# A change to a kernel

A Trainium2 kernel in Tile for eight cores. Each change is traced through the code before it is run; then its result is given, and at the end why.

## The inputs

From the reference program:

~~~python
kernel_name = 'mk_recurrent_d1_jaxref_r8_442af5'
~~~

The reference program's inputs, by name, type and shape, before any split over the cores:

~~~text
L0_attn_x: bfloat16 [2, 1024, 512]
L0_attn_Wq: bfloat16 [512, 512]
L0_attn_Wkv: bfloat16 [512, 256]
L0_attn_Wo: bfloat16 [512, 512]
L0_attn_bo: bfloat16 [512]
L0_ffn_gate_w: bfloat16 [1376, 512]
L0_ffn_up_w: bfloat16 [1376, 512]
L0_ffn_down_w: bfloat16 [512, 1376]
L0_ffn_gate_a: bfloat16 [16, 512]
L0_ffn_gate_b: bfloat16 [1376, 16]
L0_ffn_up_a: bfloat16 [16, 512]
L0_ffn_up_b: bfloat16 [1376, 16]
L0_ffn_down_a: bfloat16 [16, 1376]
L0_ffn_down_b: bfloat16 [512, 16]
~~~

## The kernel

This version passes the check below.

~~~python
from contextlib import ExitStack
import concourse.bass as bass
import concourse.tile as tile
from concourse import mybir
from concourse.libnrt import PhysicalAddress, get_dma_mask_from_physical, logical_to_physical_core_id
BF = mybir.dt.bfloat16
F16 = mybir.dt.float16
F32 = mybir.dt.float32
ALU = mybir.AluOpType
ACTF = mybir.ActivationFunctionType
AX = mybir.AxisListType
PSUM = bass.MemoryType.PSUM
D = 512
HID = 1376
SH = HID // 8
RANK = 16
NT = 11
SBW = 2 * 4 * SH + NT * 64
SHIFT = 152.0
EPS = 1e-5
GROUPS = [list(range(8))]
def input_shard_spec():
    return {}
def hw(t):
    return 128 if t < 10 else HID - 1280
def kernel(tc: tile.TileContext, ins: dict, outs: list) -> None:
    nc = tc.nc
    ins = {k: v[:] for k, v in ins.items()}
    x = ins["L0_attn_x"]
    out = outs[0][:]
    pid = nc.partition_id()
    c = pid % 4
    b = pid // 4
    with (
        tc.tile_pool(name="const", bufs=1) as cp,
        tc.tile_pool(name="work", bufs=2) as wp,
        tc.tile_pool(name="pp", bufs=8) as pp,
        tc.tile_pool(name="ps_s", bufs=3, space=PSUM) as ps_s,
        tc.tile_pool(name="ps_a", bufs=1, space=PSUM) as ps_a,
        tc.tile_pool(name="ps_m", bufs=1, space=PSUM) as ps_m,
        tc.manual_schedule(),
    ):
        ve, ac, gp, pe = nc.vector, nc.scalar, nc.gpsimd, nc.tensor
        xown = cp.tile([128, 2, 512], BF, name="xown")
        xv = x.rearrange("b (t i f) d -> b f i t d", t=2, i=128, f=4)
        nc.sync.dma_start(out=xown[:, 0, :], in_=xv[bass.ds(b, 1), bass.ds(c, 1), :, 0, :])
        ac.dma_start(out=xown[:, 1, :], in_=xv[bass.ds(b, 1), bass.ds(c, 1), :, 1, :])
        wkv = cp.tile([128, 4, 256], BF, name="wkv")
        nc.sync.dma_start(out=wkv[:], in_=ins["L0_attn_Wkv"].rearrange("(k p) n -> p k n", p=128))
        wq = cp.tile([128, 4, 512], BF, name="wq")
        gub = cp.tile([86, 2, 2, 16], BF, name="gub")
        gua = cp.tile([112, 2, 2, 512], BF, name="gua")
        dwa = cp.tile([80, HID], BF, name="dwa")
        db = cp.tile([64, 16], BF, name="db")
        ones_f = cp.tile([128, 128], F32, name="ones_f")
        zz = cp.tile([128, 512], BF, name="zz")
        ve.memset(ones_f[:], 1.0)
        ve.memset(zz[:], 0.0)
        ve.memset(gua[64:96, :, :, :], 0.0)
        wo = cp.tile([128, 4, 512], BF, name="wo")
        bo = cp.tile([1, 512], BF, name="bo")
        def fsl(n):
            return ins[n][bass.ds(pid * SH, SH), :].rearrange("(f p) d -> p f d", p=86)
        for a, n in enumerate(("gate", "up")):
            nc.sync.dma_start(out=gub[:, a, :, :], in_=fsl(f"L0_ffn_{n}_b"))
        nc.sync.dma_start(out=wq[:], in_=ins["L0_attn_Wq"].rearrange("(k p) n -> p k n", p=128))
        for a, n in enumerate(("gate", "up")):
            nc.sync.dma_start(out=gua[0:86, a, :, :], in_=fsl(f"L0_ffn_{n}_w"))
            nc.sync.dma_start(out=gua[96:112, a, :, :], in_=ins[f"L0_ffn_{n}_a"].unsqueeze(1).to_broadcast([16, 2, 512]))
        nc.sync.dma_start(out=db[:], in_=ins["L0_ffn_down_b"][bass.ds(pid * 64, 64), :])
        for f in range(2):
            for r0, r1, src in (
                (0, 64, ins["L0_ffn_down_w"][bass.ds(pid * 64, 64), :]),
                (64, 80, ins["L0_ffn_down_a"]),
            ):
                nc.sync.dma_start(
                    out=dwa[r0:r1, f * 688 : f * 688 + 688].rearrange("p (r s) -> p r s", r=8),
                    in_=src.rearrange("p (r f s) -> f p r s", r=8, f=2)[f],
                )
        ident_f = cp.tile([128, 128], F32, name="ident_f")
        id16 = cp.tile([128, 128], F16, name="id16")
        idb = cp.tile([128, 128], BF, name="idb")
        rgu = cp.tile([112, 2, 2, 86], BF, name="rgu")
        rdn = cp.tile([80, 64], BF, name="rdn")
        onec = cp.tile([128, 1], BF, name="onec")
        gsend = cp.tile([128, 4, 4, 4], BF, name="gsend")
        onesb = cp.tile([1, 128], BF, name="onesb")
        epst = cp.tile([128, 1], F32, name="epst")
        rowi = cp.tile([128, 1], F32, name="rowi")
        mrow = cp.tile([128, 4, 32], F32, name="mrow")
        ve.memset(epst[:], EPS)
        gp.affine_select(
            out=ident_f[:], in_=ones_f[:], pattern=[[-1, 128]], compare_op=ALU.is_equal,
            fill=0.0, base=0, channel_multiplier=1,
        )
        for g in range(4):
            gp.iota(
                rowi[32 * g : 32 * g + 32, :], pattern=[[0, 1]], base=0, channel_multiplier=1,
                allow_small_or_imprecise_dtypes=True,
            )
        for g in range(4):
            gp.iota(
                mrow[32 * g : 32 * g + 32, :, :], pattern=[[1, 4], [4, 32]], base=-g, channel_multiplier=-4,
                allow_small_or_imprecise_dtypes=True,
            )
        ve.memset(rgu[64:96, :, :, :], 0.0)
        wkvv = wkv[:].rearrange("p k (h g a e) -> p k h g a e", h=2, g=4, a=2)
        wk2 = cp.tile([128, 4, 4, 2, 16], BF, name="wk2")
        wv2 = cp.tile([128, 4, 2, 4, 16], BF, name="wv2")
        wq2 = cp.tile([128, 4, 4, 4, 2, 16], BF, name="wq2")
        wqv = wq[:].rearrange("p k (g h r e) -> p k h r g e", g=4, h=2, r=4)
        vaug = cp.tile([128, 2, 8, 4, 32], F16, name="vaug")
        vz = vaug[:].rearrange("p b j g e -> p (b j g) e")
        gp.memset(vz[:, :, 16:32], 0.0)
        gp.memset(vz[:, :, 16:17], 1.0)
        tab = cp.tile([128, 2, 5], F32, name="tab")
        sel = cp.tile([128, 2, 5], F32, name="sel")
        tiny = cp.tile([128, 1], F32, name="tiny")
        m4 = cp.tile([128, 4, 32], BF, name="m4")
        mask = cp.tile([128, 32], BF, name="mask")
        selv = cp.tile([128, 64], F16, name="selv")
        own, nown, e16, qb, qm = ([sel[:, h, i : i + 1] for h in range(2)] for i in range(5))
        half = (b, 1 - b)
        xnT = cp.tile([128, 4, 256], F16, name="xnT")
        kT = [[cp.tile([128, 4, 128], F16, name=f"kT{h}{q}") for q in range(2)] for h in range(2)]
        qT = [[cp.tile([128, 4, 128], F16, name=f"qT{h}{t}") for t in range(2)] for h in range(2)]
        stats = cp.tile([128, 2, 6], F32, name="stats")
        mv = cp.tile([128, 2, 2], F32, name="mv")
        sd = cp.tile([128, 2], F32, name="sd")
        rs = cp.tile([128, 2], F32, name="rs")
        kb = cp.tile([128, 2], F32, name="kb")
        kvs = cp.tile([128, 2, 8, 32], F16, name="kvs")
        kraw = cp.tile([128, 8, 8, 32], F16, name="kraw")
        vraw = cp.tile([128, 8, 8, 32], F16, name="vraw")
        def busy(n, pool=ps_m, tag="m"):
            pz = pool.tile([128, 512], F32, name="pz", tag=tag)
            for _ in range(n):
                pe.matmul(pz[:], zz[:, 0:128], zz[:], start=True, stop=True)
        def place_wq():
            for h in range(2):
                for rep in range(4):
                    ve.tensor_copy(wq2[:, :, rep, :, bass.ds(half[h], 1), :].squeeze(3), wqv[:, :, h, rep])
        send = cp.tile([128, SBW], BF, name="send")
        wgu = cp.tile([128, 8, 2, 8, 86], BF, name="wgu")
        wdn = cp.tile([128, 8, NT, 64], BF, name="wdn")
        wguf = wgu[:].rearrange("p a f r s -> p a (f r s)")
        def prep_bt():
            pb = ps_s.tile([128, 4, 86], F32, name="mb", tag="S")
            for a in range(2):
                for f in range(2):
                    pe.matmul(
                        pb[96:112, 2 * a + f, :], gub[:, a, f, :], idb[0:86, 0:86], start=True, stop=True,
                        tile_position=(0, 96),
                    )
            ac.copy(rgu[96:112].rearrange("p a f s -> p (a f) s"), pb[96:112])
        def prep_bd():
            pb = ps_s.tile([128, 64], F32, name="mbd", tag="S")
            pe.matmul(pb[64:80], db[:], idb[0:64, 0:64], start=True, stop=True, tile_position=(0, 64))
            ac.copy(rdn[64:80], pb[64:80])
        def prep_gu(f):
            pw = ps_s.tile([128, 8, 128], F32, name="mw", tag="S")
            for a in range(2):
                for k in range(4):
                    pe.matmul(
                        pw[:, 4 * a + k, 0:86], gua[:, a, f, k * 128 : k * 128 + 128], rgu[:, a, f, :],
                        start=True, stop=True,
                    )
            ac.copy(
                send[:, 4 * SH * f : 4 * SH * (f + 1)].rearrange("p (a s) -> p a s", a=8), pw[:, :, 0:86]
            )
        def prep_dn():
            pd = ps_s.tile([128, 16, 64], F32, name="md", tag="S")
            for t in range(NT):
                m = hw(t)
                pe.matmul(pd[0:m, t, :], dwa[:, 128 * t : 128 * t + m], rdn[:], start=True, stop=True)
            ve.tensor_scalar(
                send[:, 8 * SH : SBW - 64], pd[:, 0:10].rearrange("p t d -> p (t d)"), 0.5, None, op0=ALU.mult
            )
            ve.tensor_scalar(send[0:96, SBW - 64 : SBW], pd[0:96, 10, :], 0.5, None, op0=ALU.mult)
        ve.tensor_copy(id16[:], ident_f[:])
        ve.tensor_copy(idb[:], ident_f[:])
        ve.tensor_copy(selv[:], id16[:, bass.ds(b * 64, 64)])
        for t in range(2):
            ve.bn_stats(stats[:, t, :], xown[:, t, :])
            ve.bn_aggr(mv[:, t, :], stats[:, t, :])
            ac.activation(sd[:, t : t + 1], mv[:, t, 1:2], ACTF.Sqrt, bias=epst[:])
        warm = cp.tile([128, 1], F32, name="warm")
        ac.activation(warm[:], sd[:, 1:2], ACTF.Exp, scale=-1.0)
        xns = []
        for t in range(2):
            ve.reciprocal(rs[:, t : t + 1], sd[:, t : t + 1])
            xn = wp.tile([128, 512], F16, name="xn")
            ve.tensor_scalar(
                xn[:], xown[:, t, :], mv[:, t, 0:1], rs[:, t : t + 1], op0=ALU.subtract, op1=ALU.mult
            )
            xns.append(xn)
        for h in range(2):
            ve.tensor_copy(wk2[:, :, :, bass.ds(half[h], 1), :].squeeze(3), wkvv[:, :, h, :, 0, :])
        pts = []
        busy(10)
        for t in range(2):
            pt = ps_s.tile([128, 4, 128], F16, name="mt", tag="S")
            for k in range(4):
                pe.transpose(pt[:, k, :], xns[t][:, k * 128 : k * 128 + 128], id16[:])
            pts.append(pt)
        ve.tensor_copy(xnT[:, :, 0:128], pts[0][:])
        ac.copy(xnT[:, :, 128:256], pts[1][:])
        for h in range(2):
            ve.tensor_copy(wv2[:, :, h, :, :], wkvv[:, :, h, :, 1, :])
        ve.tensor_copy(rgu[0:86].rearrange("p a f s -> p (a f) s"), idb[0:86, 0:86].unsqueeze(1).to_broadcast([86, 4, 86]))
        ve.tensor_copy(rdn[0:64], idb[0:64, 0:64])
        ve.memset(send[96:128, SBW - 64 : SBW], 0.0)
        prep_bt()
        busy(1)
        ve.tensor_scalar(tab[:, 0, 0:1], rowi[:], 16.0, None, op0=ALU.is_lt)
        ve.tensor_scalar(tab[:, 1, 0:1], rowi[:], 16.0, None, op0=ALU.is_ge)
        ve.tensor_scalar(tab[:, 0, 2:3], rowi[:], 16.0, None, op0=ALU.is_equal)
        ve.tensor_scalar(tab[:, 1, 2:3], rowi[:], 0.0, None, op0=ALU.is_equal)
        ve.tensor_scalar(tab[:, :, 1:2], tab[:, :, 0:1], -0.5, None, op0=ALU.mult)
        ve.tensor_scalar(tab[:, :, 3:4], tab[:, :, 2:3], -SHIFT, None, op0=ALU.mult)
        ve.tensor_scalar(tab[:, :, 4:5], tab[:, :, 2:3], -1.0, 1.0, op0=ALU.mult, op1=ALU.add)
        ve.tensor_scalar(tiny[:], tab[:, 0, 2:3], 2.0**-104, None, op0=ALU.mult)
        for h in range(2):
            ve.tensor_copy(sel[:, h : h + 1, :], tab[:, bass.ds(half[h], 1), :])
        place_wq()
        ve.tensor_scalar(m4[:], mrow[:], 0.0, None, op0=ALU.is_ge)
        ve.tensor_copy(mask[:].unsqueeze(1), m4[:, bass.ds(c, 1), :])
        ve.memset(onesb[:], 1.0)
        ve.memset(onec[:], 1.0)
        kf = kvs[:].rearrange("p a j s -> p a (j s)")
        pk = []
        for a, w in enumerate((wk2, wv2)):
            p_ = ps_s.tile([128, 256], F32, name="mk", tag="S")
            for k in range(4):
                pe.matmul(
                    p_[:], w[:, k].rearrange("p a b e -> p (a b e)"), xnT[:, k, :], start=k == 0, stop=k == 3,
                )
            pk.append(p_)
        ac.copy(kf[:, 0, :], pk[0][:])
        ac.copy(kf[:, 1, :], pk[1][:])
        qraw = cp.tile([128, 4, 128], F16, name="qraw")
        pqs = []
        def q_mm(t):
            if t == 0:
                pq = ps_a.tile([128, 4, 128], F32, name="mq0", tag="O")
            else:
                pq = ps_m.tile([128, 4, 128], F32, name="mq", tag="m")
            for rep in range(4):
                for k in range(4):
                    pe.matmul(
                        pq[:, rep, :], wq2[:, k, rep].rearrange("p g z e -> p (g z e)"),
                        xnT[:, k, 128 * t : 128 * t + 128], start=k == 0, stop=k == 3,
                    )
            if t == 0:
                ac.activation(qT[0][t][:], pq[:], ACTF.Identity, bias=qb[0], scale=qm[0])
                pqs.append(pq)
            else:
                ve.tensor_copy(qraw[:], pq[:])
        stack = ExitStack()
        cc = stack.enter_context(
            tc.collective(replica_groups=GROUPS, shared_outs=[kraw[:], vraw[:], wgu[:], wdn[:]], sems=6)
        )
        incs = [
            cc.remote_dma_broadcast_einops(
                dst[:], kvs[:, a], remote_sem=cc.sems[a], repeat="R p j s -> S p j R s"
            )
            for a, dst in enumerate((kraw, vraw))
        ]
        prep_gu(0)
        prep_bd()
        q_mm(0)
        prep_gu(1)
        pieces = ((0, 4, 8), (0, 0, 4), (1, 0, 8))
        for i, (f, a0, a1) in enumerate(pieces):
            o = 4 * SH * f
            incs.append(cc.remote_dma_broadcast_einops(
                wgu[:, a0:a1, f], send[:, o + 86 * a0 : o + 86 * a1].rearrange("p (a s) -> p a s", a=a1 - a0),
                remote_sem=cc.sems[2 + i], repeat="R p a s -> S p a R s",
            ))
        for a, dst in enumerate([kraw[:], vraw[:]] + [wgu[:, a0:a1, f] for f, a0, a1 in pieces]):
            cc.wait_inc(cc.sems[a], incs[a], acquire=[dst])
        def send_down():
            inc = cc.remote_dma_broadcast_einops(
                wdn[:], send[:, 8 * SH :].rearrange("p (t d) -> p t d", d=64),
                remote_sem=cc.sems[5], repeat="R p t d -> S p R t d",
            )
            cc.wait_inc(cc.sems[5], inc, acquire=[wdn[:]])
            stack.close()
        def k_recv(h, q):
            eng = gp if q or h else ve
            if q == 0 and h == 0:
                ve.tensor_scalar(kb[:, 0:1], kraw[:, 0, 0, 0:1], nown[0], e16[0], op0=ALU.mult, op1=ALU.add)
            eng.tensor_scalar(
                kT[h][q][:].rearrange("p j (c s) -> p j c s", c=4),
                kraw[:, 4 * q : 4 * q + 4, 4 * h : 4 * h + 4, :], own[h], kb[:, h : h + 1], op0=ALU.mult, op1=ALU.add,
            )
        def v_recv(q, pool=ps_m, tag="m"):
            pv = pool.tile([128, 2, 4, 64], F32, name="mvv", tag=tag)
            for h in range(2):
                for jj in range(4):
                    pe.matmul(
                        pv[:, h, jj, :], vraw[:, 4 * q + jj, 4 * h : 4 * h + 4, :].rearrange("p c s -> p (c s)"),
                        selv[:], start=True, stop=True,
                    )
            for h in range(2):
                ve.tensor_copy(
                    vaug[:, h, 4 * q : 4 * q + 4, :, 0:16], pv[:, h].rearrange("p j (g e) -> p j g e", g=4)
                )
        def load_rest():
            gp.memset(wo[:, :, 0:1], 0.0)
            gp.memset(bo[:, 0:1], 0.0)
            for gl in range(2):
                for h in range(2):
                    nc.sync.dma_start(
                        out=wo[64 * gl : 64 * gl + 64, 2 * h : 2 * h + 2, :],
                        in_=ins["L0_attn_Wo"].rearrange("(gp gl h p) d -> gl h p gp d", gp=2, gl=2, h=2, p=64)[gl, h],
                    )
            nc.sync.dma_start(out=bo[:], in_=ins["L0_attn_bo"].unsqueeze(0))
        pending, late, tailq = [], [], []
        hid = cp.tile([128, NT + 1, 256], BF, name="hid")
        g2 = cp.tile([128, 2, 512], F32, name="g2")
        gsum = cp.tile([1, 1], F32, name="gsum")
        gall = cp.tile([128, 8, 64], BF, name="gall")
        goodn = cp.tile([1, 1], mybir.dt.int32, name="goodn")
        ctxT = [cp.tile([128, 4, 128], BF, name=f"ctx{t}") for t in range(2)]
        def ffn_up():
            for t in range(NT):
                m = hw(t)
                pg = ps_m.tile([128, 2, 256], F32, name="mg", tag="m")
                for a in (1, 0):
                    for k in range(4):
                        pe.matmul(
                            pg[0:m, a, :],
                            wguf[:, 4 * a + k, 128 * t : 128 * t + m], xnT[:, k, :], start=k == 0, stop=k == 3,
                        )
                    if a == 1:
                        yield
                sb = wp.tile([128, 2, 256], F32, name="sb")
                ve.tensor_copy(sb[0:m], pg[0:m])
                def post(t=t, m=m, sb=sb):
                    th = wp.tile([128, 256], F32, name="th")
                    ac.activation(th[0:m], sb[0:m, 0, :], ACTF.Tanh, scale=0.5)
                    gu = wp.tile([128, 256], F32, name="gu")
                    gp.tensor_tensor(gu[0:m], sb[0:m, 0, :], sb[0:m, 1, :], op=ALU.mult)
                    late.append(lambda: ve.scalar_tensor_tensor(
                        hid[0:m, t, :], th[0:m], 1.0, gu[0:m], op0=ALU.add, op1=ALU.mult
                    ))
                pending.append(post)
                yield
        def ffn_down(t):
            pf = ps_m.tile([128, 512], F32, name="mf", tag="m")
            for u in range(NT):
                m = hw(u)
                pe.matmul(
                    pf[:].rearrange("p (r d) -> p r d", r=8),
                    hid[0:m, u, t * 128 : t * 128 + 128],
                    wdn[0:m, :, u, :],
                    start=u == 0, stop=u == NT - 1,
                )
                if u % 2 and u < 10 and (t, u) != (1, 5) or (t, u) == (1, 6):
                    yield
            if t == 1:
                th = wp.tile([128, 512], F32, name="th2")
                ac.activation(th[:], pf[:], ACTF.Tanh, scale=0.5)
                for q in range(2):
                    qs = slice(256 * q, 256 * q + 256)
                    tailq.append(lambda qs=qs: ve.scalar_tensor_tensor(
                        g2[:, 1, qs], th[:, qs], 1.0, pf[:, qs], op0=ALU.add, op1=ALU.mult
                    ))
                return
            sb = wp.tile([128, 512], F32, name="sb2")
            ve.tensor_copy(sb[:], pf[:])
            def post():
                th = wp.tile([128, 512], F32, name="th2")
                ac.activation(th[:], sb[:], ACTF.Tanh, scale=0.5)
                late.append(lambda: ve.scalar_tensor_tensor(
                    g2[:, t, :], th[:], 1.0, sb[:], op0=ALU.add, op1=ALU.mult
                ))
            pending.append(post)
            yield
        every = [[cp.tile([128, 8, 256], BF, name=f"every{t}{q}") for q in range(2)] for t in range(2)]
        y = [cp.tile([128, 512], F32, name=f"y{t}") for t in range(2)]
        mine = cp.tile([128, 2, 256], BF, name="mine")
        def wo_mm(t, us, first, last):
            if first:
                pos[t] = (ps_s if t else ps_m).tile([128, 512], F32, name="mo", tag="S" if t else "m")
                pe.matmul(pos[t][:], onesb[:], bo[:], start=True, stop=False)
            for u in us:
                pe.matmul(pos[t][:], ctxT[t][:, u, :], wo[:, u, :], start=False, stop=last and u == us[-1])
        pos = {}
        def to_rank0(cc, arm, t, q):
            me = arm.logical % 8
            root = logical_to_physical_core_id(arm.logical - me, arm.node_id_4)
            pa = PhysicalAddress.from_phys(root, node_id=arm.node_id_4)
            if me:
                cc.remote_dma(
                    every[t][q][:, me, :], every[t][q][:, 0, :], remote_sem=cc.sems[2 * t + q], pid=pa.pnc,
                    routing_id=pa.rid, dma_engine_mask=get_dma_mask_from_physical(arm.pa.phys, root),
                )
            else:
                n = sum(
                    bin(get_dma_mask_from_physical(logical_to_physical_core_id(arm.logical + r, arm.node_id_4), root)).count("1")
                    for r in range(1, 8)
                )
                if t == q == 0:
                    cc.wait_entry_barrier(synchronizes=[e[:] for es in every for e in es])
                cc.wait_inc(cc.sems[2 * t + q], n, acquire=[every[t][q][:, 1:8, :]])
        def store(t):
            for q in range(2):
                qs = slice(256 * q, 256 * q + 256)
                for bb in range(2):
                    (nc.sync if bb == 0 or t == 0 else nc.scalar).dma_start(
                        out=out[bb].rearrange("(t i c) d -> t i c d", t=2, i=128, c=4)[t][:, :, qs],
                        in_=every[t][q][:, 4 * bb : 4 * bb + 4, :],
                    )
        def half_out(t, q):
            qs = slice(256 * q, 256 * q + 256)
            while tailq and t == 1:
                tailq.pop(0)()
            ve.scalar_tensor_tensor(y[t][:, qs], pos[t][:, qs], 0.5, g2[:, t, qs], op0=ALU.mult, op1=ALU.mult)
            ve.tensor_tensor(every[t][q][:, 0, :], y[t][:, qs], xown[:, t, qs], op=ALU.add)
        tail = ExitStack()
        gather = []
        def finish(t):
            if t == 0:
                gather.append(tail.enter_context(tc.collective(
                    replica_groups=GROUPS, shared_outs=[e[:] for es in every for e in es] + [gall[:]], sems=5
                )))
            cc = gather[0]
            if t:
                ginc = cc.remote_dma_broadcast_einops(
                    gall[:], gsend[:].rearrange("p a b c -> p (a b c)"), remote_sem=cc.sems[4], repeat="R p f -> S p R f"
                )
            for q in range(2):
                half_out(t, q)
            for arm in tc.SwitchCoreId([mybir.EngineType.Pool]):
                for q in range(2):
                    to_rank0(cc, arm, t, q)
            if t:
                cc.wait_inc(cc.sems[4], ginc, acquire=[gall[:]])
                tail.close()
            store(t)
        def again(t):
            half_out(t, 0)
            half_out(t, 1)
            for q in range(2):
                ve.tensor_copy(mine[:, q, :], every[t][q][:, 0, :])
            with tc.collective(replica_groups=GROUPS, shared_outs=[e[:] for e in every[t]], sems=2) as cc:
                incs = [cc.remote_dma_broadcast_einops(
                    every[t][q][:], mine[:, q, :], remote_sem=cc.sems[q], repeat="R p f -> S p R f"
                ) for q in range(2)]
                for q in range(2):
                    cc.wait_inc(cc.sems[q], incs[q], acquire=[every[t][q][:]])
            store(t)
        def sets_of(t):
            d = 4 * t
            out = []
            for h in range(2):
                out += [[(h, d, 0, 0)], [(h, d + 1, 32, 0), (h, d + 3, 96, 384)]]
                if h == 0:
                    out.append([(0, d + 2, 64, 0), (1, d + 2, 64, 256)])
                out += [[(h, j, 0, 0)] for j in range(d)]
            return out
        sets = [(t, ps) for t in range(2) for ps in sets_of(t)]
        left = {(t, h): 4 + 4 * t for t in range(2) for h in range(2)}
        Os = {}
        def scores(st):
            t, ps = st
            S = [ps_s.tile([128, 2, 512], F32, name="S", tag="S") for _ in range(2)]
            for h, j, i0, c0 in ps:
                n = 128 - i0
                for g in range(4):
                    pe.matmul(
                        S[g // 2][:, g % 2, c0 : c0 + 4 * n].rearrange("p (r n) -> p r n", r=4),
                        kT[h][j // 4][32 * g : 32 * g + 32, j % 4, :],
                        qT[h][t][32 * g : 32 * g + 32, :, i0:128],
                        start=True, stop=True,
                    )
            return S
        def expo(st, S):
            P = pp.tile([128, 2, 512], BF, name="P")
            ac.activation(P[:], S[:], ACTF.Exp, scale=0.25)
            return P
        def masks(st, P, eng2):
            t, ps = st
            for u, (h, j, i0, c0) in enumerate(ps):
                n = 128 - i0
                if j >= 4 * t:
                    dv = P[:, :, c0 : c0 + 4 * n].rearrange("p g (r n) -> p g r n", r=4)[:, :, :, 0:32]
                    (eng2 if u else ve).tensor_tensor(
                        dv, dv, mask[:].unsqueeze(1).unsqueeze(1).to_broadcast([128, 2, 4, 32]), op=ALU.mult
                    )
        def pv(t, part, Ps, groups=range(4)):
            h, j, i0, c0 = part
            full = 4 + 4 * t
            if left[t, h] == full:
                Os[t, h] = ps_a.tile([128, 4, 128], F32, name="O", tag="O")
            O, n = Os[t, h], 128 - i0
            for g in groups:
                pe.matmul(
                    O[32 * g : 32 * g + 32, :, i0:128], vaug[:, h, j, g, :],
                    Ps[g // 2][:, g % 2, c0 : c0 + 4 * n].rearrange("p (r n) -> p r n", r=4),
                    start=left[t, h] == full, stop=left[t, h] == 1, tile_position=(0, 32 * g),
                )
            left[t, h] -= groups[-1] == 3
            return left[t, h] == 0
        def norm_copy(t, h):
            osb = wp.tile([128, 4, 128], BF, name="osb")
            if (t, h) == (1, 1):
                ac.activation(osb[:], Os[t, h][:], ACTF.Identity, bias=tiny[:])
            else:
                ve.tensor_scalar(osb[:], Os[t, h][:], tiny[:], None, op0=ALU.add)
            return t, h, osb
        def norm_sum(nm):
            t, h, osb = nm
            tp = ps_a.tile([128, 6, 128], BF, name="tp", tag="O")
            pt, pc = tp[:, 0:4], tp[:, 4:6]
            for r in range(4):
                pe.transpose(pt[:, r, :], osb[:, r, :], idb[:])
            R = wp.tile([128, 4, 4], F32, name="R")
            ptv = pt.rearrange("p r (g e) -> p r g e", g=4)
            ve.reciprocal(R[:], ptv[:, :, :, 16])
            return t, h, pc, ptv, R
        def norm_div(nm):
            t, h, pc, ptv, R = nm
            cq = wp.tile([128, 4, 4, 16], BF, name="cq")
            ve.tensor_tensor(
                cq[:].rearrange("p g r e -> p r g e"), ptv[:, :, :, 0:16],
                R[:].unsqueeze(3).to_broadcast([128, 4, 4, 16]), op=ALU.mult,
            )
            W = wp.tile([128, 4, 4], F32, name="W")
            gp.tensor_scalar(W[:], R[:], 2.0**-120, 2.0**102, op0=ALU.max, op1=ALU.min)
            gp.tensor_tensor(W[:], W[:], R[:], op=ALU.subtract)
            gp.tensor_scalar(gsend[:, 2 * t + h], W[:], 0.0, None, op0=ALU.is_equal)
            return t, h, cq, pc
        def norm_ctx(nm):
            t, h, cq, pc = nm
            for u in range(2):
                pe.transpose(pc[:, u, :], cq[:, 2 * u : 2 * u + 2].rearrange("p g r e -> p (g r e)"), idb[:])
            ve.tensor_copy(ctxT[t][:, 2 * h : 2 * h + 2, :], pc)
        def fill1():
            yield from ffn_up()
            yield from ffn_down(0)
            wo_mm(0, range(1), True, False)
            yield
            wo_mm(0, range(1, 4), False, True)
            s0 = wp.tile([128, 512], F32, name="s0")
            ve.tensor_copy(s0[:], pos[0][:])
            pos[0] = s0
            late.append(lambda: finish(0))
            yield
            yield from ffn_down(1)
        def exact():
            pos4 = cp.tile([128, 4], F32, name="pos4")
            cown = cp.tile([128, 1], F32, name="cown")
            later = cp.tile([128, 4, 4, 32], F32, name="later")
            gp.iota(pos4[:], pattern=[[1, 4]], base=0, channel_multiplier=0, allow_small_or_imprecise_dtypes=True)
            ve.tensor_copy(cown[:], pos4[:, bass.ds(c, 1)])
            gp.iota(
                later[:], pattern=[[128, 4], [1, 4], [4, 32]], base=0, channel_multiplier=-4,
                allow_small_or_imprecise_dtypes=True,
            )
            ve.tensor_scalar(later[:], later[:], cown[:], -1e30, op0=ALU.is_gt, op1=ALU.mult)
            lat = later[:].rearrange("p j f i -> p (j f i)")
            for t in range(2):
                w = 512 * (t + 1)
                for h in range(2):
                    cq = wp.tile([128, 4, 4, 16], BF, name="cq")
                    for g in range(4):
                        for r in range(4):
                            S = ps_s.tile([128, 1024], F32, name="Sx", tag="S")
                            for q in range(t + 1):
                                pe.matmul(
                                    S[:, 512 * q : 512 * q + 512], qT[h][t][32 * g : 32 * g + 32, r, :],
                                    kT[h][q][32 * g : 32 * g + 32].rearrange("p j n -> p (j n)"),
                                    start=True, stop=True,
                                )
                            ss = wp.tile([128, 1024], F32, name="ss")
                            if t:
                                ve.tensor_copy(ss[:, 0:512], S[:, 0:512])
                            ve.tensor_tensor(ss[:, w - 512 : w], S[:, w - 512 : w], lat, op=ALU.add)
                            mx = wp.tile([128, 2], F32, name="mx")
                            ve.tensor_reduce(mx[:, 0:1], ss[:, 0:w], axis=AX.X, op=ALU.max)
                            ve.tensor_scalar(mx[:, 1:2], mx[:, 0:1], -0.25, None, op0=ALU.mult)
                            px = wp.tile([128, 1024], BF, name="px")
                            ls = wp.tile([128, 2], F32, name="ls")
                            ac.activation(
                                px[:, 0:w], ss[:, 0:w], ACTF.Exp, bias=mx[:, 1:2], scale=0.25, accum_out=ls[:, 0:1]
                            )
                            ve.reciprocal(ls[:, 1:2], ls[:, 0:1])
                            tx = ps_s.tile([128, 8, 128], BF, name="tx", tag="S")
                            for j in range(w // 128):
                                pe.transpose(tx[:, j, :], px[:, 128 * j : 128 * j + 128], idb[:])
                            pxT = wp.tile([128, 8, 128], BF, name="pxT")
                            ve.tensor_copy(pxT[:, 0 : w // 128], tx[:, 0 : w // 128])
                            ox = ps_a.tile([128, 16], F32, name="ox", tag="O")
                            for j in range(w // 128):
                                pe.matmul(
                                    ox[:], pxT[:, j, :], vaug[:, h, j, g, 0:16], start=j == 0, stop=j == w // 128 - 1
                                )
                            ve.tensor_scalar(cq[:, g, r, :], ox[:], ls[:, 1:2], None, op0=ALU.mult)
                    pcx = ps_a.tile([128, 2, 128], BF, name="pcx", tag="O")
                    for u in range(2):
                        pe.transpose(pcx[:, u, :], cq[:, 2 * u : 2 * u + 2].rearrange("p g r e -> p (g r e)"), idb[:])
                    ve.tensor_copy(ctxT[t][:, 2 * h : 2 * h + 2, :], pcx[:])
                wo_mm(t, range(4), True, True)
                again(t)
        k_recv(0, 0)
        ve.tensor_scalar(kb[:, 1:2], kraw[:, 0, 4, 0:1], nown[1], e16[1], op0=ALU.mult, op1=ALU.add)
        prep_dn()
        send_down()
        f1 = fill1()
        def flush(q):
            for f in q:
                f()
            q.clear()
        def between(n):
            if n == 0:
                q_mm(1)
                k_recv(0, 1)
                k_recv(1, 1)
                for h in range(2):
                    gp.tensor_scalar(qT[h][1][:], qraw[:], qm[h], qb[h], op0=ALU.mult, op1=ALU.add)
            elif n == 1:
                v_recv(0, ps_a, "O")
        todo, old, nm, stage = [], None, None, 0
        other = []
        def do_pv():
            nonlocal nm, stage
            while todo:
                t, part, Ps = todo.pop(0)
                if pv(t, part, Ps):
                    nm, stage = norm_copy(t, part[0]), 1
                    break
        for n, st in enumerate(sets):
            S = scores(st)
            P0 = expo(st, S[0])
            if n == 0:
                ve.tensor_scalar(qT[1][0][:], pqs[0][:], qm[1], qb[1], op0=ALU.mult, op1=ALU.add)
                k_recv(1, 0)
                load_rest()
            if n in (8, 9, 11, 12):
                i = (8, 9, 0, 11, 12).index(n) if n < 10 else n - 9
                gp.memset(every[i // 2][i % 2][:, 1:8, :].bitcast(F32), 0.0)
            if n == 2:
                v_recv(1, ps_a, "O")
            if old is not None:
                for P in old[1]:
                    masks(old[0], P, gp if n > 3 else ve)
            flush(pending)
            P1 = expo(st, S[1])
            between(n)
            if todo and n > 2 and not stage:
                do_pv()
                stage *= 2
            if n > 1:
                next(f1, None)
            late_pv = n in (2, 7)
            if stage == 3:
                norm_ctx(nm)
            elif stage == 2:
                nm = norm_sum(nm)
            if n > 1:
                next(f1, None)
            if stage == 3:
                stage = 0
                do_pv()
            elif stage == 2:
                nm = norm_div(nm)
            elif n == 2:
                do_pv()
            if old is not None:
                (t, ps), Ps = old
                for part in ps:
                    (other if part[0] != ps[0][0] else todo).append((t, part, Ps))
                if ps[0][:2] == (1, 4 * t):
                    todo.extend(other)
                    other.clear()
                if stage != 2 and n != 1 and not late_pv:
                    do_pv()
            flush(late)
            stage += stage > 0
            old = (st, (P0, P1))
        flush(pending)
        flush(late)
        part = old[0][1][0]
        pv(1, part, old[1], range(2))
        wo_mm(1, (), True, False)
        pv(1, part, old[1], range(2, 4))
        nm = norm_copy(1, part[0])
        next(f1, None)
        nm = norm_div(norm_sum(nm))
        for _ in f1:
            pass
        norm_ctx(nm)
        wo_mm(1, range(2), False, False)
        wo_mm(1, range(2, 4), False, True)
        finish(1)
        pgc = ps_a.tile([1, 512], F32, name="gc", tag="O")
        pe.matmul(pgc[:], onec[:], gall[:].rearrange("p r f -> p (r f)"), start=True, stop=True)
        ve.tensor_reduce(gsum[:], pgc[:], axis=AX.X, op=ALU.add)
        ve.tensor_copy(goodn[:], gsum[:])
        total = nc.values_load(goodn[:], min_val=0, max_val=8 * 128 * 64)
        with tc.If(total < 8 * 128 * 64):
            exact()
~~~

## The check

Each version is built for the chip and then run in the instruction-level simulator with its race detector on. The run must end, and the outputs must be finite and agree with the reference within bounds. A version can fail by a data race, a semaphore race, a deadlock, NaN or inf, wrong values, a read of memory that it has not written, or a refusal by the build. The simulator fills memory that was never written with NaN and refuses most reads of bytes that still belong to an earlier tile. Tile gives a tile its slot at its first write; tiles of one tag take their slots in the order in which the code first writes them, while other ready work may be reordered; a deadlock over slots is found when the kernel is built.

## Change 1, to the kernel above

~~~diff
--- before.py
+++ after.py
@@ -406,13 +406,16 @@
                     cc.wait_entry_barrier(synchronizes=[e[:] for es in every for e in es])
                 cc.wait_inc(cc.sems[2 * t + q], n, acquire=[every[t][q][:, 1:8, :]])
         def store(t):
-            for q in range(2):
-                qs = slice(256 * q, 256 * q + 256)
-                for bb in range(2):
-                    (nc.sync if bb == 0 or t == 0 else nc.scalar).dma_start(
-                        out=out[bb].rearrange("(t i c) d -> t i c d", t=2, i=128, c=4)[t][:, :, qs],
-                        in_=every[t][q][:, 4 * bb : 4 * bb + 4, :],
-                    )
+            for arm in tc.SwitchCoreId([mybir.EngineType.SP]):
+                if arm.logical % 8:
+                    continue
+                for q in range(2):
+                    qs = slice(256 * q, 256 * q + 256)
+                    for bb in range(2):
+                        nc.sync.dma_start(
+                            out=out[bb].rearrange("(t i c) d -> t i c d", t=2, i=128, c=4)[t][:, :, qs],
+                            in_=every[t][q][:, 4 * bb : 4 * bb + 4, :],
+                        )
         def half_out(t, q):
             qs = slice(256 * q, 256 * q + 256)
             while tailq and t == 1:
@@ -639,11 +642,6 @@
                 ve.tensor_scalar(qT[1][0][:], pqs[0][:], qm[1], qb[1], op0=ALU.mult, op1=ALU.add)
                 k_recv(1, 0)
                 load_rest()
-            if n in (8, 9, 11, 12):
-                i = (8, 9, 0, 11, 12).index(n) if n < 10 else n - 9
-                gp.memset(every[i // 2][i % 2][:, 1:8, :].bitcast(F32), 0.0)
-            if n == 2:
-                v_recv(1, ps_a, "O")
             if old is not None:
                 for P in old[1]:
                     masks(old[0], P, gp if n > 3 else ve)
~~~

### Trace

1. Hunks in order.
 - Hunk 1, `store(t)`: the four output DMAs per `t` move inside `for arm in tc.SwitchCoreId([mybir.EngineType.SP])`. Arms with `arm.logical % 8` nonzero emit nothing. All DMAs now go on `nc.sync`; for t=1, bb=1 they used `nc.scalar` before. It touches `out` and the four `every[t][q]` tiles.
 - Hunk 2a: the `gp.memset(every[i // 2][i % 2][:, 1:8, :].bitcast(F32), 0.0)` at n = 8, 9, 11, 12 goes away. It touches slots 1..7 of `every`.
 - Hunk 2b: `if n == 2: v_recv(1, ps_a, "O")` goes away. It touches one `ps_a` tile of tag O, `vraw[:, 4:8]`, and `vaug[:, h, 4:8, :, 0:16]`.

2. Hunk 1, question: do the stores on rank 0 read only landed bytes?
 - Slot 0 of `every[t][q]` is written by `ve.tensor_tensor(every[t][q][:, 0, :], y[t][:, qs], xown[:, t, qs], op=ALU.add)` in `half_out`.
 - Slots 1..7 on the root are covered by `cc.wait_inc(cc.sems[2 * t + q], n, acquire=[every[t][q][:, 1:8, :]])`. For t=0 both q wait on sems 0 and 1; for t=1 on sems 2 and 3.
 - The store slices `4 * bb : 4 * bb + 4` give 0..3 and 4..7, all inside slots 0..7. The acquire names the bytes that the DMA reads, so the root's sources are ordered.
 - `nc.sync` is a hardware-descriptor queue and a plain copy is legal there. The Trainium skill's DMA page says that DMAs from the several issuing engines run on the same 16 DMA engines, so the loss of the scalar queue costs only issue time.

3. Hunk 1, question: does the switch itself build with arms left empty by `continue`? `to_rank0` already sits inside a switch on Pool, with arms of differing bodies. An empty arm on SP is not shown in the printed lines, and the builder's treatment of it is not stated. This stays a small uncertainty.
 - Ranks 1..7 no longer write `out` in the normal path. In the passing version their stores placed their own half output in slot 0 and zeros in slots 1..7. That is not the full result, so those outputs cannot have been compared as the answer. How an unwritten output there is treated is not visible.

4. Hunk 2a, question: who now reads slots 1..7 of `every` on a non-root rank?
 - `to_rank0` with `me` nonzero reads `every[t][q][:, 0, :]` only; the `[:, me, :]` operand is the remote destination on the root.
 - The old reader was `store`, and it is now skipped there.
 - In the fallback, `again(t)` copies slot 0 to `mine`, then the broadcast fills all eight slots and `cc.wait_inc(cc.sems[q], incs[q], acquire=[every[t][q][:]])` precedes `store`.
 - So no reader is left without a writer. The four tiles are now first named by `shared_outs=[e[:] for es in every for e in es]` rather than by a local write. `kraw`, `wgu` and `gall` are also named as shared outputs with no earlier local write, so this use has a printed counterpart. The entry barrier's `synchronizes` list stays.

5. Hunk 2b, question: is `vaug` for j = 4..7 written anywhere else?
 - Writers of `vaug`: `gp.memset(vz[:, :, 16:32], 0.0)`, `gp.memset(vz[:, :, 16:17], 1.0)`, and `ve.tensor_copy(vaug[:, h, 4 * q : 4 * q + 4, :, 0:16], ...)` in `v_recv(q)`.
 - Calls to `v_recv`: `between(1)` has `v_recv(0, ps_a, "O")`, which gives j = 0..3 for both h. The q=1 call was the removed line. Neither hunk adds another, and no other function names `vaug` as an output.
 - Left state: `vaug[:, h, 4:8, g, 16:32]` holds 1, 0, ..., 0; `vaug[:, h, 4:8, g, 0:16]` has no writer for either h.
 - `vaug` comes from the `const` pool with one buffer and its own name, so no other code fills those bytes under that name.

6. Next: are j = 4..7 read? The `sets` list by hand.
 - t=0, d=0: n=0 [(0,0)]; n=1 [(0,1),(0,3)]; n=2 [(0,2),(1,2)]; n=3 [(1,0)]; n=4 [(1,1),(1,3)]. All have j at most 3, so the first half reads written columns.
 - t=1, d=4: n=5 [(0,4,0,0)]; n=6 [(0,5),(0,7)]; n=7 [(0,6),(1,6)]; n=8..11 (0,0)..(0,3); n=12 [(1,4)]; n=13 [(1,5),(1,7)]; n=14..17 (1,0)..(1,3).
 - At n=6, `old` is set 5; `todo` gets (1, (0,4,0,0), Ps). A following `do_pv()` pops it, and `pv` issues `pe.matmul(O[32 * g : 32 * g + 32, :, i0:128], vaug[:, h, j, g, :], ...)` with h=0, j=4, g=0.
 - The stationary operand is 32 columns by 128 partitions. Columns 16..31 are written, columns 0..15 are not. This is certain on every core and every schedule, since no instruction writes them at any time.
 - The last set, n=17 with j=3, reads written bytes, but its group already accumulated the j=4..7 parts.

7. What follows from that read. If the read is let through, unwritten memory is NaN in the simulator, so rows 0..15 of each 32-row group of `Os[1, 0]` would become NaN in the accumulation. `norm_copy`, the transposes and `norm_div` would carry them into `ctxT[1]`, `pos[1]`, `y[1]` and `every[1][q]`. `exact()` offers no rescue: for t=1 it too reads `vaug[:, h, j, g, 0:16]` with j up to 7.

8. Other effects of 2b. One `ps_a` O tile fewer in the order, with one buffer: `v_recv(0)` at n=1, then the O tile of (0, 0), and so on. Fewer tiles make no new cycle. `vraw[:, 4:8]` is still received and waited on through `cc.sems[1]`, only unread; the wait is unaffected. `kT` for q=1 still comes from `between(0)`, so the scores for t=1 are sound and only the value side is missing.

9. Weighing. The store switch and the memset removal close, except for builder behaviour of an empty SP arm. The dropped `v_recv(1, ps_a, "O")` leaves columns 0..15 of `vaug` for j = 4..7 without any writer, and the first matmul of set 5 reads them on all eight cores. The forecast is a failure on that read of never-written memory; if the report comes only from the value, it would be the NaN that the same read carries on.

Verdict before the run: it reads memory that it has not written, or goes out of bounds (chance of passing: 3 in 100).

### Result

The version read memory that it had not written, or went out of bounds.

~~~text
concourse.bass_interp.WorkerFailure: Worker process crashed during simulation: 1 (exit code 1), 2 (exit code 1), 3 (exit code 1), 4 (exit code 1), 5 (exit code 1), 6 (exit code 1), 8 (exit code 1)
Worker 1 raised RuntimeError: Attempt to read data for sbuf tensor vaug_175 (id: 31) accessed memory that's partially uninitialized
(The other workers' errors are in this exception's `raised`, and on stderr.)
~~~

## Trying a fix

Steps 5 and 6 of the trace found this fault. The message's `vaug_175` is the tile `vaug`, whose columns 0..15 for j = 4..7 lost their only writer with `v_recv(1, ps_a, "O")`; set 5's first matmul reads them. The repair has to bring back that call at n == 2, before those sets.

~~~diff
--- before.py
+++ after.py
@@ -643,4 +643,6 @@
                 k_recv(1, 0)
                 load_rest()
+            if n == 2:
+                v_recv(1, ps_a, "O")
             if old is not None:
                 for P in old[1]:
~~~

The call returns to its old place, so all of `vaug` is written before n = 6 and the order of the O tiles is that of the passing version. The crash may have hidden two other risks: the SP switch with its empty arms, and slots 1..7 of `every` without their memset. The non-root cores neither read those slots nor store them now, and the root waits for them. Unwritten outputs on seven cores remain the main doubt. Chance of passing: 77 in 100.

The patched version passed the check.

The patched version passes, so the restored call cures the fault: every column of `vaug` has a writer again before set 5. It gives up only the deletion of that call; the guarded `store(t)` and the removed memsets stay. They passed together with it, and neither was run alone. That set 5's matmul made the refused read is an inference from the code. The patched version was not run on a chip.

## Why change 1 failed

The rule, from the stated check and the message, is that a plain matmul may not read memory which was never written. Before the change `v_recv(1, ps_a, "O")` at n = 2 met it: it filled the value columns for j = 4 to 7 ahead of set 5, the first set that needs them.

On a chip the values would be wrong too, by inference: those columns would be whatever SBUF held, and `exact()` reads the same columns (not run).

The trace in hindsight. The forecast was right, by the true cause. Steps 5 and 6 decided it: the search for other callers of `v_recv`, and the list of sets up to the first j of 4. The recount of the sets agrees: 5 for t=0 and 13 for t=1, n=0 to 17. Step 3 left open the builder's treatment of empty SP arms and of outputs that seven ranks no longer write. The patched version keeps both and passes, which settles them for this check; it also passes without the memsets of step 4. Step 3's remark that the other ranks' outputs "cannot have been compared" was an inference from the code, with the comparison itself unseen.

To carry over. When a change deletes a call to a helper that fills one part of a tile per argument, list the remaining calls by argument and find the first loop trip that reads the part left out; a memset of neighbouring columns does not cover it.
